# FFN tail: interleaving the last projection tiles and their residual adds with the top-k threshold search, and splitting the search's maximum into three parts

A Trainium2 kernel in raw Bass, reviewed for correctness before it was run.

## The reference

~~~python
import numpy as np
import jax
import jax.numpy as jnp
def _softmax(x, axis=-1):
    return jax.nn.softmax(x, axis=axis)
def _gelu(x):
    return jax.nn.gelu(x, approximate=True)
def _silu(x):
    return jax.nn.silu(x)
def _sigmoid(x):
    return jax.nn.sigmoid(x)
def _layernorm(x, axis=-1, eps=1e-05):
    m = jnp.mean(x, axis=axis, keepdims=True)
    v = jnp.var(x, axis=axis, keepdims=True)
    return (x - m) / jnp.sqrt(v + eps)
def _scatter_add(tgt, idx, src, axis=0):
    return tgt.at[idx].add(src)
def _segment_sum(src, seg, n):
    return jax.ops.segment_sum(src, seg, n)
kernel_name = 'mk_flamingo_gated_d1_seqx_r4_21a56a'
def setup_inputs(seed: int=0):
    np.random.seed(seed)
    _w = jnp.asarray
    def _rec_inputs():
        import jax
        import jax.numpy as jnp
        _rk = jax.random.key(seed)
        x = -0.0003929 + 0.9999 * jax.random.normal(jax.random.fold_in(_rk, 1), (2, 1024, 256), jnp.float32)
        _lenS = 1024 - jax.random.randint(jax.random.fold_in(_rk, 7), (2,), 0, max(1, 1024 // 4) + 1, jnp.int32)
        _lenS2 = 77 - jax.random.randint(jax.random.fold_in(_rk, 8), (2,), 0, max(1, 77 // 4) + 1, jnp.int32)
        _ctx_1024P = jax.random.normal(jax.random.fold_in(_rk, 11), (2, 16, 256), jnp.float32)
        _ctx_1024c = jax.random.dirichlet(jax.random.fold_in(_rk, 511), 0.3 * jnp.ones((16,), jnp.float32), (2, 77))
        _ctx_1024t = jnp.einsum('bsk,bkd->bsd', _ctx_1024c, _ctx_1024P)
        _ctx_1024t = _ctx_1024t * jax.lax.rsqrt(jnp.mean(jnp.square(_ctx_1024t)) + 1e-12) * 0.953939
        ctx_1024 = 0.000227908 + 0.99994 * (_ctx_1024t + 0.3 * jax.random.normal(jax.random.fold_in(_rk, 611), (2, 77, 256), jnp.float32))
        _g = jax.random.normal(jax.random.fold_in(_rk, 9001), (2, 1), jnp.float32)
        _g = jnp.sign(_g) * jnp.maximum(jnp.abs(_g), 1.0) + (_g == 0) * 1.0
        g_xattn = _g[0]
        g_ffn = _g[1]
        return (x, ctx_1024, g_xattn, g_ffn)
    x, ctx_1024, g_xattn, g_ffn = _rec_inputs()
    def _L0_xattn_setup():
        import jax, jax.numpy as jnp
        import numpy as np
        DIM = 256
        HEADS = 16
        HEAD_DIM = 64
        INNER = HEADS * HEAD_DIM
        SCALE = 8.0
        LN_EPS = 1e-05
        NORM_EPS = 1e-12
        def layer_norm(x, g, b):
            m = jnp.mean(x, axis=-1, keepdims=True)
            v = jnp.mean((x - m) ** 2, axis=-1, keepdims=True)
            return (x - m) * jax.lax.rsqrt(v + LN_EPS) * g + b
        def l2_normalize(x):
            n = jnp.sqrt(jnp.sum(x * x, axis=-1, keepdims=True))
            return x / jnp.maximum(n, NORM_EPS)
        key = jax.random.key(seed)
        ks = jax.random.split(key, 8)
        B, N, T = (4, 1024, 64)
        s = 0.02
        return {'x': jax.random.normal(ks[0], (B, N, DIM), jnp.float32), 'context': jax.random.normal(ks[1], (B, T, DIM), jnp.float32), 'Wq': jax.random.normal(ks[2], (DIM, INNER), jnp.float32) * s, 'Wkv': jax.random.normal(ks[3], (DIM, 2 * INNER), jnp.float32) * s, 'Wo': jax.random.normal(ks[4], (INNER, DIM), jnp.float32) * s, 'null_kv': jax.random.normal(ks[5], (2, HEAD_DIM), jnp.float32), 'q_scale': jnp.ones((HEAD_DIM,), jnp.float32), 'k_scale': jnp.ones((HEAD_DIM,), jnp.float32), 'ln_in_g': jnp.ones((DIM,), jnp.float32), 'ln_in_b': jnp.zeros((DIM,), jnp.float32), 'ln_ctx_g': jnp.ones((DIM,), jnp.float32), 'ln_ctx_b': jnp.zeros((DIM,), jnp.float32), 'ln_out_g': jnp.ones((DIM,), jnp.float32), 'ln_out_b': jnp.zeros((DIM,), jnp.float32)}
    _L0_xattn_all = _L0_xattn_setup()
    _L0_xattn_in = {k: v for k, v in _L0_xattn_all.items() if k in ('Wq', 'Wkv', 'Wo', 'null_kv', 'q_scale', 'k_scale', 'ln_in_g', 'ln_in_b', 'ln_ctx_g', 'ln_ctx_b', 'ln_out_g', 'ln_out_b')}
    del _L0_xattn_all
    def _L0_ffn_setup():
        import jax, jax.numpy as jnp
        import numpy as np
        N_EMBD = 256
        ITER_SIZE = 4 * N_EMBD
        FULL_SIZE = 3 * ITER_SIZE
        R = 0.7
        def _topk_mask(ck, k):
            probs = jax.nn.softmax(ck, axis=-1)
            _, idx = jax.lax.top_k(probs, k)
            b = jnp.arange(probs.shape[0])[:, None]
            return jnp.zeros_like(probs).at[b, idx].set(1.0)
        def _forward(x, Wm, Wp, Wc1, Wc2):
            B = x.shape[0]
            base = jnp.zeros((B, FULL_SIZE), x.dtype).at[:, :ITER_SIZE].set(1.0)
            def step(carry, _):
                xc, active, history, done = carry
                h = jnp.einsum('btc,fc->btf', xc, Wm) * active[:, None, :]
                h = jax.nn.relu(h)
                x_new = jnp.einsum('btf,cf->btc', h, Wp)
                pooled = x_new.mean(axis=1)
                ck = jnp.einsum('bd,fd->bf', jax.nn.relu(jnp.einsum('bc,dc->bd', pooled, Wc1)), Wc2)
                new_mask = _topk_mask(ck, ITER_SIZE)
                combined = jnp.clip(history + new_mask, 0.0, 1.0)
                novelty = (combined - history).sum(axis=1).mean() / ITER_SIZE
                done_next = jnp.logical_or(done, novelty < R)
                x_out = jnp.where(done, xc, x_new)
                active_out = jnp.where(done, active, new_mask)
                history_out = jnp.where(done, history, combined)
                return ((x_out, active_out, history_out, done_next), None)
            init = (x, base, base, jnp.array(False))
            (x_fin, _, _, _), _ = jax.lax.scan(step, init, None, length=3)
            return x_fin
        key = jax.random.key(seed)
        ks = jax.random.split(key, 5)
        B, T = (8, 256)
        s = 0.02
        return {'x': jax.random.normal(ks[0], (B, T, N_EMBD), jnp.float32), 'Wm': jax.random.normal(ks[1], (FULL_SIZE, N_EMBD), jnp.float32) * s, 'Wp': jax.random.normal(ks[2], (N_EMBD, FULL_SIZE), jnp.float32) * s, 'Wc1': jax.random.normal(ks[3], (N_EMBD // 4, N_EMBD), jnp.float32) * s, 'Wc2': jax.random.normal(ks[4], (FULL_SIZE, N_EMBD // 4), jnp.float32) * s}
    _L0_ffn_all = _L0_ffn_setup()
    _L0_ffn_in = {k: v for k, v in _L0_ffn_all.items() if k in ('Wm', 'Wp', 'Wc1', 'Wc2')}
    del _L0_ffn_all
    return {'x': x, 'ctx_1024': ctx_1024, 'g_xattn': g_xattn, 'g_ffn': g_ffn, 'L0_xattn_Wq': _L0_xattn_in['Wq'], 'L0_xattn_Wkv': _L0_xattn_in['Wkv'], 'L0_xattn_Wo': _L0_xattn_in['Wo'], 'L0_xattn_null_kv': _L0_xattn_in['null_kv'], 'L0_xattn_q_scale': _L0_xattn_in['q_scale'], 'L0_xattn_k_scale': _L0_xattn_in['k_scale'], 'L0_xattn_ln_in_g': _L0_xattn_in['ln_in_g'], 'L0_xattn_ln_in_b': _L0_xattn_in['ln_in_b'], 'L0_xattn_ln_ctx_g': _L0_xattn_in['ln_ctx_g'], 'L0_xattn_ln_ctx_b': _L0_xattn_in['ln_ctx_b'], 'L0_xattn_ln_out_g': _L0_xattn_in['ln_out_g'], 'L0_xattn_ln_out_b': _L0_xattn_in['ln_out_b'], 'L0_ffn_Wm': _L0_ffn_in['Wm'], 'L0_ffn_Wp': _L0_ffn_in['Wp'], 'L0_ffn_Wc1': _L0_ffn_in['Wc1'], 'L0_ffn_Wc2': _L0_ffn_in['Wc2']}
def reference(x, ctx_1024, g_xattn, g_ffn, L0_xattn_Wq, L0_xattn_Wkv, L0_xattn_Wo, L0_xattn_null_kv, L0_xattn_q_scale, L0_xattn_k_scale, L0_xattn_ln_in_g, L0_xattn_ln_in_b, L0_xattn_ln_ctx_g, L0_xattn_ln_ctx_b, L0_xattn_ln_out_g, L0_xattn_ln_out_b, L0_ffn_Wm, L0_ffn_Wp, L0_ffn_Wc1, L0_ffn_Wc2):
    import jax
    import jax.numpy as jnp
    def _L0_xattn_ref(x, context, Wq, Wkv, Wo, null_kv, q_scale, k_scale, ln_in_g, ln_in_b, ln_ctx_g, ln_ctx_b, ln_out_g, ln_out_b):
        import jax, jax.numpy as jnp
        import numpy as np
        DIM = 256
        HEADS = 16
        HEAD_DIM = 64
        INNER = HEADS * HEAD_DIM
        SCALE = 8.0
        LN_EPS = 1e-05
        NORM_EPS = 1e-12
        def layer_norm(x, g, b):
            m = jnp.mean(x, axis=-1, keepdims=True)
            v = jnp.mean((x - m) ** 2, axis=-1, keepdims=True)
            return (x - m) * jax.lax.rsqrt(v + LN_EPS) * g + b
        def l2_normalize(x):
            n = jnp.sqrt(jnp.sum(x * x, axis=-1, keepdims=True))
            return x / jnp.maximum(n, NORM_EPS)
        B, N, _ = x.shape
        T = context.shape[1]
        xn = layer_norm(x, ln_in_g, ln_in_b)
        cn = layer_norm(context, ln_ctx_g, ln_ctx_b)
        q = xn @ Wq
        kv = cn @ Wkv
        k, v = jnp.split(kv, 2, axis=-1)
        def split_heads(t):
            b, s, _ = t.shape
            return t.reshape(b, s, HEADS, HEAD_DIM).transpose(0, 2, 1, 3)
        q, k, v = (split_heads(q), split_heads(k), split_heads(v))
        nk = jnp.broadcast_to(null_kv[0], (B, HEADS, 1, HEAD_DIM))
        nv = jnp.broadcast_to(null_kv[1], (B, HEADS, 1, HEAD_DIM))
        k = jnp.concatenate([k, nk], axis=2)
        v = jnp.concatenate([v, nv], axis=2)
        q = l2_normalize(q) * q_scale
        k = l2_normalize(k) * k_scale
        scores = jnp.einsum('bhid,bhkd->bhik', q, k) * SCALE
        attn = jax.nn.softmax(scores, axis=-1)
        out = jnp.einsum('bhik,bhkd->bhid', attn, v)
        out = out.transpose(0, 2, 1, 3).reshape(B, N, INNER)
        out = out @ Wo
        return layer_norm(out, ln_out_g, ln_out_b)
    def _L0_ffn_ref(x, Wm, Wp, Wc1, Wc2):
        import jax, jax.numpy as jnp
        import numpy as np
        N_EMBD = 256
        ITER_SIZE = 4 * N_EMBD
        FULL_SIZE = 3 * ITER_SIZE
        R = 0.7
        def _topk_mask(ck, k):
            probs = jax.nn.softmax(ck, axis=-1)
            _, idx = jax.lax.top_k(probs, k)
            b = jnp.arange(probs.shape[0])[:, None]
            return jnp.zeros_like(probs).at[b, idx].set(1.0)
        def _forward(x, Wm, Wp, Wc1, Wc2):
            B = x.shape[0]
            base = jnp.zeros((B, FULL_SIZE), x.dtype).at[:, :ITER_SIZE].set(1.0)
            def step(carry, _):
                xc, active, history, done = carry
                h = jnp.einsum('btc,fc->btf', xc, Wm) * active[:, None, :]
                h = jax.nn.relu(h)
                x_new = jnp.einsum('btf,cf->btc', h, Wp)
                pooled = x_new.mean(axis=1)
                ck = jnp.einsum('bd,fd->bf', jax.nn.relu(jnp.einsum('bc,dc->bd', pooled, Wc1)), Wc2)
                new_mask = _topk_mask(ck, ITER_SIZE)
                combined = jnp.clip(history + new_mask, 0.0, 1.0)
                novelty = (combined - history).sum(axis=1).mean() / ITER_SIZE
                done_next = jnp.logical_or(done, novelty < R)
                x_out = jnp.where(done, xc, x_new)
                active_out = jnp.where(done, active, new_mask)
                history_out = jnp.where(done, history, combined)
                return ((x_out, active_out, history_out, done_next), None)
            init = (x, base, base, jnp.array(False))
            (x_fin, _, _, _), _ = jax.lax.scan(step, init, None, length=3)
            return x_fin
        return _forward(x, Wm, Wp, Wc1, Wc2)
    x = x + jnp.tanh(g_xattn[0]) * _L0_xattn_ref(_layernorm(x, axis=-1), ctx_1024, L0_xattn_Wq, L0_xattn_Wkv, L0_xattn_Wo, L0_xattn_null_kv, L0_xattn_q_scale, L0_xattn_k_scale, L0_xattn_ln_in_g, L0_xattn_ln_in_b, L0_xattn_ln_ctx_g, L0_xattn_ln_ctx_b, L0_xattn_ln_out_g, L0_xattn_ln_out_b)
    x = x + jnp.tanh(g_ffn[0]) * _L0_ffn_ref(_layernorm(x, axis=-1), L0_ffn_Wm, L0_ffn_Wp, L0_ffn_Wc1, L0_ffn_Wc2)
    return x
_drawn_inputs = setup_inputs
def setup_inputs(seed=0):
    import zlib
    import numpy as np
    out = dict(_drawn_inputs(seed))
    spreads = {'L0_xattn_q_scale': (1.0, 0.2),
     'L0_xattn_k_scale': (1.0, 0.2),
     'L0_xattn_ln_in_g': (1.0, 0.2),
     'L0_xattn_ln_in_b': (0.0, 0.31),
     'L0_xattn_ln_ctx_g': (1.0, 0.2),
     'L0_xattn_ln_ctx_b': (0.0, 0.1),
     'L0_xattn_ln_out_g': (1.0, 0.2),
     'L0_xattn_ln_out_b': (0.0, 0.1)}
    factors = {}
    for name, (base, spread) in spreads.items():
        noise = np.random.default_rng([zlib.crc32(name.encode()), seed]).standard_normal(out[name].shape)
        drawn = base * np.exp(spread * noise) if base else spread * noise
        out[name] = jnp.asarray(drawn.astype(out[name].dtype))
    for name, factor in factors.items():
        out[name] = (out[name] * factor).astype(out[name].dtype)
    return out
~~~

## The kernel before

This version passed the check below.

Parts that the change does not touch are left out, as marked.

~~~python
from contextlib import ExitStack
import concourse.bass as bass
from concourse import mybir
F32 = mybir.dt.float32
F32R = mybir.dt.float32r
I32 = mybir.dt.int32
ALU = mybir.AluOpType
ACT = mybir.ActivationFunctionType
AX = mybir.AxisListType
P = 128
HEADS, HD = 16, 64
SCALE = 8.0
LN_EPS = 1e-5
NORM_EPS = 1e-12
R = 0.7
RSQRT_GUESS = float(0x5F3759DF)
SPREAD = 64
class Chain:
    def __init__(self, eng, sem):
        self.eng, self.sem, self.n = eng, sem, 0
    def put(self, instruction):
        self.n += 1
        instruction.then_inc(self.sem, 1)
    def do(self, instruction):
        self.put(instruction)
        self.eng.wait_ge(self.sem, self.n)
def rsqrt(dve, do, y, v, t):
    yi = y.bitcast(I32)
    do(dve.tensor_scalar(yi, v.bitcast(I32), 1, None, ALU.arith_shift_right))
    do(dve.tensor_scalar(yi, yi, -1.0, RSQRT_GUESS, ALU.mult, ALU.add))
    for _ in range(3):
# ... lines 32 to 34 left out
def flamingo_block(nc, x, ctx_in, g_xattn, g_ffn, Wq, Wkv, Wo, null_kv, q_scale, k_scale,
                   ln_in_g, ln_in_b, ln_ctx_g, ln_ctx_b, ln_out_g, ln_out_b,
                   WmT, WpT, Wc1T, Wc2T, out):
    B, N, D = x.shape
    J = ctx_in.shape[1]
    KEYS = J + 1
    PACK = HEADS * KEYS
    KT = (PACK + P - 1) // P
    PAIRS = HEADS // 2
    INNER = HEADS * HD
    TILES = B * N // P
    CT = 4
    CW = CT * P
    CH = TILES // CT
    CPB = CH // B
    DK = D // P
    FULL = WmT.shape[1]
    ITER = FULL // 3
    FT = ITER // P
    FTF = FULL // P
    HID = Wc1T.shape[1]
    PAIRW = 2 * KEYS
    PADW = P + PAIRW + P
    WIN = 256
    QT = 2
    QW = QT * P
    QC = TILES // QT
    QPB = QC // B
    QG = PAIRS // 2
    NEW_MAX = R * ITER * B
# ... lines 65 to 69 left out
    with es:
        def sem(name):
            return es.enter_context(nc.semaphore(name))
        LO = 16512
        END = nc.sbuf_usable_end
        top = [LO]
        def place(name, shape, dt, offset=None):
            nbytes = 4
            for s in shape[1:]:
                nbytes *= s
            nbytes = (nbytes + 31) // 32 * 32
            if offset is None:
                offset = top[0]
                top[0] += nbytes
# ... lines 84 to 86 left out
        es.enter_context(nc.sbuf_tensor("fence", [P, (END - LO) // 4 - 8], F32))
# ... lines 88 to 95 left out
        G = place("G", [P, D], F32)
        TB = place("TB", [P, D], F32)
# ... lines 98 to 112 left out
        E = place("E", [P, 2, KT * P], F32)
# ... lines 114 to 134 left out
        o_raw = top[0]
        wm_raw = place("wm_raw", [P, DK, ITER], F32)
        o_wp = top[0]
        wp_raw = place("wp_raw", [P, FT, D], F32)
        Wo_s = place("Wo_s", [P, PAIRS, D], F32, o_raw)
        VB = place("VB", [P, PAIRS, PADW], F32, o_xc)
        VC = place("VC", [P, PAIRS, J], F32, o_xc + PAIRS * PADW * 4)
# ... lines 142 to 149 left out
        cz = place("cz", [J, B, D], F32, o_u)
        Wmh = place("Wmh", [P, DK, ITER], F32R, o_wq)
        Wml = place("Wml", [P, DK, ITER], F32R, o_wq + DK * ITER * 4)
        Wph = place("Wph", [P, FT, D], F32R, o_q)
        Wpl = place("Wpl", [P, FT, D], F32R, o_q + FT * D * 4)
        hw = FT * CW * 4
        hh = [place("hh0", [P, FT, CW], F32R, o_vw), place("hh1", [P, FT, CW], F32R, o_q + hw)]
        hl = [place("hl0", [P, FT, CW], F32R, o_vw + hw), place("hl1", [P, FT, CW], F32R, o_q + 2 * hw)]
        assert 2 * FT * D * 4 <= hw and o_vw + 2 * hw <= o_wq and o_q + 3 * hw <= o_z
        zF = place("zF", [P, CT, D], F32, o_sq)
        w_c2 = place("w_c2", [HID, FULL], F32, o_xc - FULL * 4)
# ... lines 161 to 164 left out
        yo = place("yo", [P, 2, CT, D], F32, o_raw)
        ck = place("ck", [P, FULL], F32, o_vw + 2 * hw)
        over = place("over", [P, FULL], F32, o_vw + 2 * hw + FULL * 4)
        assert o_vw + 2 * hw + 2 * FULL * 4 <= o_wq + 2 * DK * ITER * 4
        ps = es.enter_context(nc.psum_tensor("ps", [P, 8, 512], F32))
        BQ = 0
        BX = 1
        BS = (2, 3, 4)
        BT = (5, 6)
        BV = 7
        BH = (0, 1, 5, 6)
        BY = (2, 7)
        BC = (3, 4)
        BCF = ((0, 1), (0, 1), (3, 4), (3, 4))
# ... lines 179 to 187 left out
        in_gb = cols("in_gb", 2 * DK).rearrange("p (a k) -> p a k", a=2)
        cx_gb = cols("cx_gb", 2 * DK).rearrange("p (a k) -> p a k", a=2)
        sc2 = cols("sc2", 2)
        qk = cols("qk", 1)
        nv = cols("nv", 1)
        st_a = cols("st_a", 6 * B).rearrange("p (b s) -> p b s", b=B)
        mv_a = cols("mv_a", 2 * B).rearrange("p (b s) -> p b s", b=B)
        nw_a = cols("nw_a", 3 * B).rearrange("p (s b) -> p s b", b=B)
        st_n = cols("st_n", 18).rearrange("p (n s) -> p n s", n=3)
        mv_n = cols("mv_n", 12).rearrange("p (q n s) -> p q n s", q=2, n=3)
        var_n = cols("var_n", 6).rearrange("p (q n) -> p q n", q=2)
        rs_n = cols("rs_n", 3 * (TILES + 3)).rearrange("p (t n) -> p t n", n=3)
        nb_n = cols("nb_n", 3 * (TILES + 3)).rearrange("p (t n) -> p t n", n=3)
        rt_n = cols("rt_n", 6).rearrange("p (q n) -> p q n", q=2)
        rs_f, nb_f = (a[:, 3:, 2] for a in (rs_n, nb_n))
        st_z = cols("st_z", 6 * CT).rearrange("p (k s) -> p k s", k=CT)
        mv_z = cols("mv_z", 2 * CT).rearrange("p (k s) -> p k s", k=CT)
        nw_z = cols("nw_z", 3 * CT).rearrange("p (s k) -> p s k", s=3)
        rq = cols("rq", QT * HEADS)
        rqv = cols("rqv", QT * HEADS)
        rqt = cols("rqt", QT * HEADS)
        den = cols("den", 2 * HEADS).rearrange("p (a h) -> p a h", a=2)
        rden = cols("rden", 2 * HEADS).rearrange("p (a h) -> p a h", a=2)
        kss = cols("kss", B * HEADS)[0:KEYS]
        krk = cols("krk", B * HEADS)[0:KEYS]
        krt = cols("krt", B * HEADS)[0:KEYS]
        hs = cols("hs", FT * CH).rearrange("p (j c) -> p j c", j=FT)
        hb = cols("hb", FT * B).rearrange("p (j b) -> p j b", j=FT)
        plT = cols("plT", DK * B).rearrange("p (k b) -> p k b", k=DK)
        srch = cols("srch", 16)
        assert used[0] <= 624, used[0]
        g_at = [o_kb]
        def later(name, shape, dt=F32):
            nbytes = 4
            for s in shape[1:]:
                nbytes *= s
            nbytes = (nbytes + 31) // 32 * 32
            g_at[0] += nbytes
            assert g_at[0] <= o_z, name
            return place(name, shape, dt, g_at[0] - nbytes)
        TOK = CH * CW
        gx = later("gx", [P, DK, TOK])
        gn = later("gn", [P, DK, TOK])
        ghm = later("ghm", [P, CH, CW])
        gwm = later("gwm", [P, DK, P])
        gwp = later("gwp", [P, D])
        grow = later("grow", [P, FULL])
        gtmp = later("gtmp", [P, FULL])
        geq = later("geq", [P, FULL])
        gidx = later("gidx", [P, FULL])
        gidx_i = later("gidx_i", [P, FULL], I32)
        gfid = later("gfid", [P, FTF])
        gfid_i = later("gfid_i", [P, FTF], I32)
        gones = later("gones", [P, P])
        gr = later("gr", [HID, B, P])
        gmask = later("gmask", [P, 4, B, FTF])
        g_act, g_hist, g_new, g_comb = (gmask[:, a].rearrange("p b j -> p (b j)") for a in range(4))
        gdiff = later("gdiff", [P, B * FTF])
        gck = later("gck", [P, FTF])
        grank = later("grank", [P, 2, FTF])
        gs = later("gs", [P, 32])
        gout = later("gout", [P, 2, CT, D])
        x_in = [sem(f"x_in{c}") for c in range(CH)]
        gate_in, wq_in, wk_in, wv_in, wo_in, ctx_dma, par_in, nullk_in, wm_in, wc_in = map(
            sem, ("gate_in", "wq_in", "wk_in", "wv_in", "wo_in", "ctx_dma", "par_in", "nullk_in", "wm_in", "wc_in"))
        y_out = [sem(f"y_out{c}") for c in range(CH)]
        consts = sem("consts")
# ... lines 255 to 274 left out
        pe_kT, kb_hi, kb_lo, pe_v, vb_ready, vb_again, nullv_put, pe_vwp, vw_hi, vw_lo = map(
            sem, ("pe_kT", "kb_hi", "kb_lo", "pe_v", "vb_ready", "vb_again", "nullv_put", "pe_vwp", "vw_hi", "vw_lo"))
        search_pe, search_dve, ck_copied, flag_ready = map(
            sem, ("search_pe", "search_dve", "ck_copied", "flag_ready"))
        g_w, g_h, g_relu, g_y, g_add, g_small, g_pe, g_copy, g_iota, g_out, g_sum, g_z, g_turn = map(
            sem, ("g_w", "g_h", "g_relu", "g_y", "g_add", "g_small", "g_pe", "g_copy", "g_iota", "g_out", "g_sum",
                  "g_z", "g_turn"))
        G_PE = 1 + 2 * B + 1
        G_SMALL = 2 + B + 3
        held = sem("held")
        g_out2 = [sem(f"g_out{c}") for c in range(CH)]
        VG = [(0, 3), (3, 3), (6, 2)]
        VBK = (BS[0], BS[1], BV)
        VWJ = [(b, m) for b in range(B) for m in range(0, KT, 2)]
        VWN = len(VWJ) // B
        VW_BANK = [(BV, BS[2])[n % 2] if n < VWN else BQ for n in range(len(VWJ))]
        VW_STEP = {2 + n: VWN + n for n in range(VWN)}
        PG = [(k0, min(k0 + 4, KT)) for k0 in range(0, KT, 4)]
# ... lines 293 to 296 left out
        VW_AT = {n: t for t, n in VW_STEP.items()}
# ... lines 298 to 304 left out
        def general_dve(dve):
# ... lines 306 to 329 left out
            K = 24 + 4 * B * FTF
            with dve.Fori(0, 3) as s:
# ... lines 332 to 346 left out
                dve.wait_ge(g_add, CH * (s * FTF + FTF) + CH)
                do(dve.tensor_reduce(gp, gn[:, :, :].rearrange("p k (b t) -> p (k b) t", b=B), AX.X, ALU.add))
                dve.tensor_scalar(gp, gp, 1.0 / N, None, ALU.mult).then_inc(g_small, 1)
                dve.wait_ge(g_pe, s * G_PE + 1)
                for b in range(B):
                    do(dve.tensor_scalar(gr[:, b, :], ps[0:HID, 7, b:b + 1].to_broadcast([HID, P]), 0.0, None,
                                         ALU.max))
                dve.sem_inc(g_small, 1)
                for b in range(B):
# ... lines 356 to 359 left out
                    with dve.Fori(0, FTF) as j:
# ... lines 361 to 363 left out
                        mine = gck[:, bass.ds(j, 1)]
                        link(dve.tensor_scalar(gtmp[:, :], grow[:, :], mine, None, ALU.is_gt, ALU.add,
                                               accum_out=gs[:, 16:17]), 1)
                        link(dve.tensor_scalar(geq[:, :], grow[:, :], mine, None, ALU.is_equal), 2)
                        link(dve.scalar_tensor_tensor(gtmp[:, :], gidx[:, :], gfid[:, bass.ds(j, 1)], geq[:, :],
                                                      ALU.is_lt, ALU.mult, accum_out=gs[:, 17:18]), 3)
                        link(dve.tensor_tensor(grank[:, 0, bass.ds(j, 1)], gs[:, 16:17], gs[:, 17:18], ALU.add), 4)
                    at[0] += 4 * FTF
                    do(dve.tensor_scalar(gmask[:, 2, b, :], grank[:, 0, :], ITER - 0.5, None, ALU.is_lt))
                    dve.sem_inc(g_small, 1)
                do(dve.tensor_tensor(g_comb, g_hist, g_new, ALU.max))
                do(dve.tensor_tensor(gdiff[:, :], g_comb, g_hist, ALU.subtract))
                do(dve.tensor_reduce(nn, gdiff[:, :], AX.X, ALU.add))
                dve.sem_inc(g_small, 1)
                dve.wait_ge(g_pe, s * G_PE + G_PE)
                do(dve.tensor_scalar(more, done, -1.0, 1.0, ALU.mult, ALU.add))
                do(dve.tensor_scalar(gn[:, :, :], gn[:, :, :], more, None, ALU.mult))
                do(dve.scalar_tensor_tensor(gx[:, :, :], gx[:, :, :], done, gn[:, :, :], ALU.mult, ALU.add))
                for old, new in ((g_act, g_new), (g_hist, g_comb)):
                    do(dve.tensor_scalar(new, new, more, None, ALU.mult))
                    do(dve.scalar_tensor_tensor(old, old, done, new, ALU.mult, ALU.add))
                do(dve.tensor_scalar(nov, ps[:, 7, 0:1], NEW_MAX, None, ALU.is_lt))
                do(dve.tensor_tensor(done, done, nov, ALU.max))
                while at[0] < 2 + K:
                    do(dve.memset(gs[:, 31:32], 0.0))
# ... lines 389 to 396 left out
        def _(sp):
# ... lines 398 to 408 left out
            sp.wait_ge(pe_vwp, len(VWJ))
            sp.dma_start(wm_raw[:, :, :], wm_v[:, :, 0:ITER]).then_inc(wm_in, 16)
            sp.wait_ge(pe_xT, QC)
            with nc.allow_non_contiguous_dma(reason="rows of 256 bytes"):
                sp.dma_start(w_c1[:, :, :], Wc1T.rearrange("(k p) h -> p k h", p=P)).then_inc(wc_in, 16)
            sp.wait_ge(x1_ready, TILES)
            sp.wait_ge(pe_q, QC * QG)
            sp.dma_start(w_c2[:, :], Wc2T).then_inc(wc_in, 16)
            for c in range(CH):
                sp.wait_ge(y_ready, CT * c + CT)
# ... lines 419 to 437 left out
        def _(pool):
# ... lines 439 to 509 left out
            gx = tg[:, 0:1]
            pool.tensor_scalar(G[:, :], G[:, :], gx, None, ALU.mult).then_inc(g_done, 1)
            pool.tensor_scalar(TB[:, :], TB[:, :], gx, None, ALU.mult).then_inc(g_done, 1)
            pool.wait_ge(g_done, 2)
            for t in steps:
# ... lines 515 to 536 left out
        def _(act):
# ... lines 538 to 762 left out
            for f in range(CH):
# ... lines 764 to 767 left out
                for j in range(FT):
                    n = FT * f + j
                    act.wait_ge(pe_h, n + 1)
                    act.activation(hh[f % 2][:, j, :], ps[:, BH[n % 4], :], ACT.Relu,
                                   accum_out=hs[:, j, f:f + 1]).then_inc(h_hi, 1)
                    if j == 1 and f in (1, 2):
                        xc_high(f + 1)
            act.wait_ge(search_pe, 4)
            act.wait_ge(h_lo, FT * CH)
            act.activation(ck[:, 0:1024], ps[:, 0:2, :].rearrange("p b n -> p (b n)"), ACT.Copy).then_inc(ck_copied, 1)
            act.activation(ck[:, 1024:2048], ps[:, 5:7, :].rearrange("p b n -> p (b n)"), ACT.Copy).then_inc(ck_copied, 1)
            act.activation(ck[:, 2048:3072], ps[:, 3:5, :].rearrange("p b n -> p (b n)"), ACT.Copy).then_inc(ck_copied, 1)
            act.wait_ge(flag_ready, 1)
            go = act.value_load(flag[0:1, 0:1])
# ... lines 782 to 797 left out
        def _(dve):
            chain = Chain(dve, dve_chain)
            do, put = chain.do, chain.put
            def first_norm(c):
# ... lines 802 to 804 left out
                for k in range(CT):
                    (put if k < CT - 1 else do)(dve.bn_aggr(mv_z[:, k, :], st_z[:, k, :]))
                do(dve.tensor_scalar(nw_z[:, 0, :], mv_z[:, :, 1], 1.0 + LN_EPS, LN_EPS * LN_EPS, ALU.mult, ALU.add))
                rsqrt(dve, do, nw_z[:, 1, :], nw_z[:, 0, :], nw_z[:, 2, :])
# ... lines 809 to 835 left out
            def read_sums(c):
                if c >= QC:
                    return
                dve.wait_ge(pe_rT, c + 1)
                dve.tensor_scalar(rqv, ps[:, BX, 0:QT * HEADS], NORM_EPS * NORM_EPS, None,
                                  ALU.max).then_inc(sums_read, 1)
            def query_norms(c):
                if c >= QC:
# ... lines 844 to 848 left out
            def scale_scores(t, g):
                if t >= TILES:
                    return
                n = 4 * t + g
                if t % QT == 0 and g == 0:
                    dve.wait_ge(rq_ready, t // QT + 1)
                dve.wait_ge(pe_scores, n + 1)
# ... lines 856 to 860 left out
            def sum_exps(t):
# ... lines 862 to 864 left out
                do(dve.tensor_reduce(den[:, t % 2, :], E[:, t % 2, 0:PACK].rearrange("p (h j) -> p h j", h=HEADS),
                                     AX.X, ALU.add))
                dve.reciprocal(rden[:, t % 2, :], den[:, t % 2, :]).then_inc(den_ready, 1)
            def stats(t, n):
# ... lines 869 to 882 left out
            def variances(t):
                n0, n1 = norms(t)
                par = t % 2
                if n0 == 0:
                    ins = dve.tensor_scalar(var_n[:, par, 0:1], mv_n[:, par, 0, 1:2], 1.0 + LN_EPS, LN_EPS * LN_EPS,
                                            ALU.mult, ALU.add)
                    if n1 == 1:
                        ins.then_inc(var_ready, 1)
                m0 = max(n0, 1)
                if n1 > m0:
                    dve.tensor_scalar(var_n[:, par, m0:n1], mv_n[:, par, m0:n1, 1], LN_EPS, None,
                                      ALU.add).then_inc(var_ready, 1)
            def inverse_roots(t):
# ... lines 896 to 918 left out
            def context():
                dve.wait_ge(ctx_dma, 16)
                for b in range(B):
                    (put if b < B - 1 else do)(dve.bn_stats(st_a[0:J, b, :], cx[:, b, :]))
                for b in range(B):
                    (put if b < B - 1 else do)(dve.bn_aggr(mv_a[0:J, b, :], st_a[0:J, b, :]))
                do(dve.tensor_scalar(nw_a[0:J, 0, :], mv_a[0:J, :, 1], LN_EPS, None, ALU.add))
                rsqrt(dve, do, nw_a[0:J, 1, :], nw_a[0:J, 0, :], nw_a[0:J, 2, :])
                for b in range(B):
# ... lines 928 to 945 left out
            def key_norms():
                for b in range(B):
                    dve.wait_ge(k_squared, b + 1)
                    (put if b < B - 1 else do)(dve.tensor_reduce(
                        krt[:, HEADS * b:HEADS * b + HEADS], ksq[:, b, :].rearrange("p (h d) -> p h d", d=HD),
                        AX.X, ALU.add))
                dve.tensor_scalar(kss, krt, NORM_EPS * NORM_EPS, None, ALU.max).then_inc(kss_ready, 1)
            def scale_keys():
                dve.wait_ge(kr_guess, 1)
# ... lines 955 to 972 left out
            def values_low(n):
                if n is None:
                    return
                b, m = VWJ[n]
# ... lines 977 to 1034 left out
                    sum_exps(t)
                    stats(t, 0)
                    stats(t, 2)
                    variances(t)
                    inverse_roots(t)
                    values_low(VW_STEP.get(t))
                    copy_sums(c)
                    read_sums(c)
                    query_norms(c)
                if t == TILES - 2:
                    dve.wait_ge(wmp_hi, DK)
                    for h in range(DK):
                        dve.tensor_tensor(Wml[:, h, :], wm_raw[:, h, :], Wmh[:, h, :].bitcast(F32),
                                          ALU.subtract).then_inc(wmp_lo, 1)
                if t == TILES - 1:
                    dve.wait_ge(wmp_hi, DK + 2)
                    for h in range(2):
                        dve.tensor_tensor(Wpl[:, 4 * h:4 * h + 4, :], wp_raw[:, 4 * h:4 * h + 4, :],
                                          Wph[:, 4 * h:4 * h + 4, :].bitcast(F32), ALU.subtract).then_inc(wmp_lo, 1)
                    xc_low(0)
                if t == TILES:
                    xc_low(1)
            def h_low(f):
                for j in range(FT):
                    n = FT * f + j
                    dve.wait_ge(h_hi, n + 1)
                    dve.scalar_tensor_tensor(hl[f % 2][:, j, :], ps[:, BH[n % 4], :], 0.0,
                                             hh[f % 2][:, j, :].bitcast(F32), ALU.max, ALU.subtract).then_inc(h_lo, 1)
                    if j == 1 and f in (1, 2):
                        xc_low(f + 1)
            def add_ffn(f):
                if f >= 2:
                    dve.wait_ge(y_out[f - 2], 16)
                for k in range(CT):
                    t = CT * f + k
                    dve.wait_ge(pe_y, t + 1)
                    dve.scalar_tensor_tensor(yo[:, f % 2, k, :], ps[:, BY[t % 2], 0:D], tg[:, 1:2],
                                             resid[:, t, :], ALU.mult, ALU.add).then_inc(y_ready, 1)
            h_low(0)
            add_ffn(0)
            h_low(1)
            add_ffn(1)
            h_low(2)
            h_low(3)
            dve.tensor_reduce(hb[:, :, :], hs[:, :, :].rearrange("p j (b c) -> p j b c", b=B), AX.X,
                              ALU.add).then_inc(search_dve, 1)
            add_ffn(2)
            bm, lo, w, pid, thr, cnt, ind, c_old, c_new, short = (srch[:, n:n + 1] for n in range(10))
            dve.wait_ge(search_pe, 1)
            dve.tensor_scalar(pooled[:, :], ps[0:B, BC[0], 0:D], 1.0 / N, None, ALU.mult).then_inc(search_dve, 1)
            dve.wait_ge(search_pe, 2)
            dve.tensor_copy(plT[:, :, :].rearrange("p k b -> p (k b)"), ps[:, BC[1], 0:DK * B]).then_inc(search_dve, 1)
            dve.wait_ge(search_pe, 3)
            for b in range(B):
                dve.tensor_scalar(rT[:, HD * b:HD * b + HD], ps[0:HID, BC[0], b:b + 1].to_broadcast([HID, HD]),
                                  0.0, None, ALU.max).then_inc(search_dve, 1)
            add_ffn(3)
            dve.wait_ge(g_iota, 1)
            do(dve.tensor_copy(pid, part_i[:, :]))
            do(dve.tensor_scalar(thr, pid, SPREAD - 0.5, -float(SPREAD), ALU.is_gt, ALU.mult))
            do(dve.scalar_tensor_tensor(pid, pid, 1.0, thr, ALU.add, ALU.add))
            dve.wait_ge(ck_copied, 3)
            do(dve.tensor_reduce(bm, ck[:, :], AX.X, ALU.max, apply_absolute_value=True))
            do(dve.tensor_scalar(lo, bm, -1.01, -1e-30, ALU.mult, ALU.add))
            do(dve.tensor_scalar(w, bm, 2.02 / SPREAD, 2e-30 / SPREAD, ALU.mult, ALU.add))
            for n in range(2):
                do(dve.tensor_scalar(thr, pid, w, lo, ALU.mult, ALU.add))
                do(dve.tensor_scalar(over[:, :], ck[:, :], thr, None, ALU.is_gt, ALU.add, accum_out=cnt))
                dve.tensor_scalar(ind, cnt, ITER - 0.5, None, ALU.is_gt).then_inc(search_dve, 1)
                dve.wait_ge(search_pe, 5 + n)
                do(dve.tensor_scalar(lo, ps[:, BC[0], 0:1], w, lo, ALU.mult, ALU.add))
                do(dve.tensor_scalar(w, w, 1.0 / SPREAD, None, ALU.mult))
            do(dve.tensor_scalar(over[:, 0:ITER], ck[:, 0:ITER], lo, None, ALU.is_gt, ALU.add, accum_out=c_old))
            do(dve.tensor_scalar(over[:, ITER:FULL], ck[:, ITER:FULL], lo, None, ALU.is_gt, ALU.add, accum_out=c_new))
            do(dve.tensor_tensor(cnt, c_old, c_new, ALU.add))
            dve.tensor_scalar(short, cnt, ITER - 0.5, None, ALU.is_lt).then_inc(search_dve, 1)
            dve.wait_ge(search_pe, 7)
            do(dve.tensor_copy(srch[0:1, 10:12], ps[0:1, BC[1], 0:2]))
            do(dve.tensor_scalar(srch[0:1, 12:13], srch[0:1, 11:12], float(FULL), srch[0:1, 10:11],
                                 ALU.mult, ALU.add))
            dve.tensor_scalar(flag[:, :], srch[0:1, 12:13], NEW_MAX, None, ALU.is_gt).then_inc(flag_ready, 1)
            dve.wait_ge(flag_ready, 1)
            go = dve.value_load(flag[0:1, 0:1])
            with dve.If(go > 0):
                general_dve(dve)
            with dve.Else():
                dve.nop()
        @block.tensor
        def _(pe):
            def three(dst, lh, ll, rh, rl, first, last):
                pe.matmul(dst, lh, rh, start=first, stop=False)
                pe.matmul(dst, lh, rl, start=False, stop=False)
                return pe.matmul(dst, ll, rh, start=False, stop=last)
            def turn_x(c):
                if c >= QC:
                    return
                pe.wait_ge(z_ready, QT * c + QT)
                if c:
                    pe.wait_ge(sums_read, c)
                for h in range(DK):
                    for k in range(QT):
                        at = QW * h + P * k
                        mm = pe.transpose(ps[:, BX, at:at + P], z[:, (QT * c + k) % CT, P * h:P * h + P], ident[:, :])
                mm.then_inc(pe_xT, 1)
            def queries(n):
                if n >= QC * QG:
                    return
# ... lines 1142 to 1147 left out
                before = QT * (c - 1) + g // 2 - 1
                if g % 2 == 0 and before in VW_STEP:
                    pe.wait_ge(vw_lo, VW_STEP[before] + 1)
                for i in range(2):
# ... lines 1152 to 1202 left out
            def key_turns():
                for b in range(B):
                    pe.wait_ge(khat_ready, b + 1)
                    for i in range(PAIRS):
                        if b and i % 4 == 0:
                            pe.wait_ge(kb_lo, 2 * (i // 4) + 2)
                        pe.transpose(ps[:, BT[i // 4], KEYS * (i % 4):KEYS * (i % 4) + KEYS],
                                     kn[:, b, P * i:P * i + P], ident[0:KEYS, 0:KEYS]).then_inc(pe_kT, 1)
            def values_times_wo(n):
                if n is None:
                    return
                b, m = VWJ[n]
# ... lines 1215 to 1224 left out
                for r in range(2):
                    lo, hi = P * (m + r), min(P * (m + r) + P, PACK)
                    over = [i for i in range(PAIRS) if PAIRW * i < hi and PAIRW * (i + 1) > lo]
                    for i in over:
                        at = P + lo - PAIRW * i
                        mm = pe.matmul(ps[:, VW_BANK[n], D * r:D * r + D], VB[:, i, at:at + P],
                                       Wo_s[:, i, :], start=i == over[0], stop=i == over[-1])
                mm.then_inc(pe_vwp, 1)
            def scores(t, g):
# ... lines 1234 to 1240 left out
                elif n == 2:
                    pe.wait_ge(vw_lo, VWN)
                if t % QT == 0 and g == 0:
                    pe.wait_ge(q_hi, QG * c + QG)
                    pe.wait_ge(q_lo, QG * c + QG)
                if n == 0:
                    pe.wait_ge(kb_lo, 4 * B)
                for i in range(2):
# ... lines 1249 to 1252 left out
                    mm = three(ps[:, BS[n % 3], PAIRW * i:PAIRW * i + WIN], qh[c % 2][:, pair, tile],
                               ql[c % 2][:, pair, tile], KBh[:, w], KBl[:, w], True, True)
                mm.then_inc(pe_scores, 1)
            def attend(s, g):
                if s < 0:
                    return
                b = s // CT // CPB
                if s % (TILES // B) == 0 and g == 0:
                    pe.wait_ge(vw_lo, (b + 1) * VWN)
                if s and g == 0:
                    pe.wait_ge(o_copied, s)
                pe.wait_ge(p_hi, len(PG) * s + g + 1)
# ... lines 1265 to 1270 left out
            def turn_probs(s, g):
# ... lines 1272 to 1274 left out
                if g == 0:
                    pe.wait_ge(normed, s + 1)
                if s < 2 and g == 0:
                    pe.wait_ge(zeroed, 4)
                if n >= 2:
# ... lines 1280 to 1344 left out
                    scores(t, 2)
                    queries(nxt + 1)
                    scores(t, 3)
                    turn_probs(t - 1, 2)
                    attend(t - 1, 0)
                    sums(nxt)
                    attend(t - 1, 1)
                    attend(t - 1, 2)
                    values_times_wo(VW_STEP.get(t))
                    sums(nxt + 1)
                    turn_sums(c)
                if t >= TILES - 1:
                    turn_ffn_in(t - TILES + 1)
            def hidden(f):
                if f == 0:
                    pe.wait_ge(wmp_lo, DK)
                pe.wait_ge(xc_hi, DK * (f + 1))
                pe.wait_ge(xc_lo, DK * (f + 1))
                for j in range(FT):
                    n = FT * f + j
                    if n >= 4:
                        pe.wait_ge(h_lo, n - 3)
                    else:
                        pe.wait_ge(p_lo, len(PG) * TILES)
                        pe.wait_ge(xc_lo, 2 * DK)
                    for k in range(DK):
                        w = slice(P * j, P * j + P)
                        mm = three(ps[:, BH[n % 4], :], Wmh[:, k, w], Wml[:, k, w],
                                   xch[:, f % 2, k, :], xcl[:, f % 2, k, :], k == 0, k == DK - 1)
                    mm.then_inc(pe_h, 1)
            def project(f):
                if f == 0:
                    pe.wait_ge(wmp_lo, DK + 2)
                    pe.wait_ge(o_copied, TILES)
                for k in range(CT):
                    t = CT * f + k
                    if t >= 2:
                        pe.wait_ge(y_ready, t - 1)
                    for j in range(FT):
                        pe.wait_ge(h_lo, FT * f + j + 1)
                        w = slice(P * k, P * k + P)
                        mm = three(ps[:, BY[t % 2], 0:D], hh[f % 2][:, j, w], hl[f % 2][:, j, w],
                                   Wph[:, j, :], Wpl[:, j, :], j == 0, j == FT - 1)
                    mm.then_inc(pe_y, 1)
            hidden(0)
            project(0)
            turn_ffn_in(2)
            hidden(1)
            project(1)
            turn_ffn_in(3)
            hidden(2)
            hidden(3)
            project(2)
            pe.wait_ge(search_dve, 1)
            pe.wait_ge(wc_in, 32)
            for j in range(FT):
                mm = pe.matmul(ps[0:B, BC[0], 0:D], hb[:, j, :], wp_raw[:, j, :], start=j == 0, stop=j == FT - 1)
            mm.then_inc(search_pe, 1)
            pe.wait_ge(search_dve, 2)
            for k in range(DK):
                mm = pe.transpose(ps[:, BC[1], B * k:B * k + B], pooled[:, P * k:P * k + P], ident[0:B, 0:B])
            mm.then_inc(search_pe, 1)
            pe.wait_ge(search_dve, 3)
            for k in range(DK):
                mm = pe.matmul(ps[0:HID, BC[0], 0:B], w_c1[:, k, :], plT[:, k, :], start=k == 0, stop=k == DK - 1)
            mm.then_inc(search_pe, 1)
            pe.wait_ge(search_dve, 3 + B)
            for j, bank in enumerate((0, 1, 5, 6, 3, 4)):
                mm = pe.matmul(ps[:, bank, :], rT[:, :], w_c2[:, 512 * j:512 * j + 512], start=True, stop=True)
            mm.then_inc(search_pe, 1)
            project(3)
            for n in range(2):
                pe.wait_ge(search_dve, 4 + B + n)
                pe.matmul(ps[:, BC[0], 0:1], ones_b[:, :], srch[:, 6:7], start=True, stop=True).then_inc(search_pe, 1)
            pe.wait_ge(search_dve, 6 + B)
            for n in range(2):
                for h in range(B):
                    mm = pe.matmul(ps[0:1, BC[1], n:n + 1], ident[:, HD * h:HD * h + 1], srch[:, 8 + n:9 + n],
                                   start=h == 0, stop=h == B - 1)
            mm.then_inc(search_pe, 1)
            pe.wait_ge(flag_ready, 1)
            go = pe.value_load(flag[0:1, 0:1])
            with pe.If(go > 0):
                for t in range(TILES):
                    pe.wait_ge(g_z, 2 * t + 1)
                    for k in range(DK):
                        mm = pe.transpose(ps[:, t % 2, P * k:P * k + P], zF[:, 0, P * k:P * k + P], ident[:, :])
                    mm.then_inc(g_turn, 1)
                with pe.Fori(0, 3) as s:
                    pe.wait_ge(g_small, s * G_SMALL + 1)
                    pe.sem_inc(held, 1)
                    with pe.Fori(0, FTF) as j:
                        n0 = CH * (s * FTF + j)
                        pe.wait_ge(g_w, (s * FTF + j) * 32 + 32)
                        pe.wait_ge(g_relu, n0 + CH)
                        for c in range(CH):
                            for k in range(DK):
                                mm = pe.matmul(ps[:, c, :], gwm[:, k, :], gx[:, k, CW * c:CW * c + CW],
                                               start=k == 0, stop=k == DK - 1)
                            mm.then_inc(g_h, 1)
                        for c in range(CH):
                            pe.wait_ge(g_relu, n0 + CH + c + 1)
                            pe.wait_ge(g_add, n0 + CH + c - 1)
                            for k in range(DK):
                                mm = pe.matmul(ps[:, 4 + 2 * (c % 2) + k, :], gwp[:, P * k:P * k + P], ghm[:, c, :],
                                               start=True, stop=True)
                            mm.then_inc(g_y, 1)
                    pe.wait_ge(g_small, s * G_SMALL + 2)
# ... lines 1453 to 1457 left out
                    for b in range(B):
                        if b:
                            pe.wait_ge(g_small, s * G_SMALL + 3 + b)
                        for j in range(6):
                            mm = pe.matmul(ps[:, j, :], gr[:, b, :], w_c2[:, 512 * j:512 * j + 512],
                                           start=True, stop=True)
                        mm.then_inc(g_pe, 1)
                        pe.wait_ge(g_copy, s * B + b + 1)
# ... lines 1466 to 1469 left out
                    pe.wait_ge(g_small, s * G_SMALL + 4 + B)
                    pe.matmul(ps[:, 7, 0:1], gones[:, :], gs[:, 3:4], start=True, stop=True).then_inc(g_pe, 1)
                pe.wait_ge(g_small, 3 * G_SMALL + 1)
                for t in range(TILES):
# ... lines 1474 to 1480 left out
_INS = ["x", "ctx_1024", "g_xattn", "g_ffn", "L0_xattn_Wq", "L0_xattn_Wkv", "L0_xattn_Wo", "L0_xattn_null_kv",
# ... lines 1482 to 1484 left out
def kernel(**inputs):
# ... lines 1486 to 1491 left out
    for name in _INS:
# ... lines 1493 to 1497 left out
        args.append(nc.dram_tensor(f"in_{name}_dram", a.shape, _mybir.dt.from_np(a.dtype), kind="ExternalInput").ap())
    shape = inputs["x"].shape
    args.append(nc.dram_tensor("out_0_dram", shape, _mybir.dt.float32, kind="ExternalOutput").ap())
# ... lines 1501 to 1504 left out
~~~

## The change

The change hides the latency of the serial threshold search behind the FFN work that remains. `project` and `add_ffn` take a list of tiles, so single output tiles can be placed between the search's PE/DVE handshakes. The absolute maximum of `ck` is taken in three 1024-column parts as each ScalarE copy lands, stored in `cmax` and then reduced to `bm`. Some `do` calls become `put` so that independent vector instructions need not wait for each other.

~~~diff
--- before.py
+++ after.py
@@ -214,8 +214,9 @@
         hs = cols("hs", FT * CH).rearrange("p (j c) -> p j c", j=FT)
         hb = cols("hb", FT * B).rearrange("p (j b) -> p j b", j=FT)
         plT = cols("plT", DK * B).rearrange("p (k b) -> p k b", k=DK)
         srch = cols("srch", 16)
+        cmax = cols("cmax", 3)
         assert used[0] <= 624, used[0]
         g_at = [o_kb]
         def later(name, shape, dt=F32):
             nbytes = 4
@@ -1061,12 +1062,12 @@
                     dve.scalar_tensor_tensor(hl[f % 2][:, j, :], ps[:, BH[n % 4], :], 0.0,
                                              hh[f % 2][:, j, :].bitcast(F32), ALU.max, ALU.subtract).then_inc(h_lo, 1)
                     if j == 1 and f in (1, 2):
                         xc_low(f + 1)
-            def add_ffn(f):
-                if f >= 2:
+            def add_ffn(f, tiles=range(CT)):
+                if f >= 2 and 0 in tiles:
                     dve.wait_ge(y_out[f - 2], 16)
-                for k in range(CT):
+                for k in tiles:
                     t = CT * f + k
                     dve.wait_ge(pe_y, t + 1)
                     dve.scalar_tensor_tensor(yo[:, f % 2, k, :], ps[:, BY[t % 2], 0:D], tg[:, 1:2],
                                              resid[:, t, :], ALU.mult, ALU.add).then_inc(y_ready, 1)
@@ -1077,38 +1078,45 @@
             h_low(2)
             h_low(3)
             dve.tensor_reduce(hb[:, :, :], hs[:, :, :].rearrange("p j (b c) -> p j b c", b=B), AX.X,
                               ALU.add).then_inc(search_dve, 1)
-            add_ffn(2)
+            add_ffn(2, [0])
             bm, lo, w, pid, thr, cnt, ind, c_old, c_new, short = (srch[:, n:n + 1] for n in range(10))
             dve.wait_ge(search_pe, 1)
             dve.tensor_scalar(pooled[:, :], ps[0:B, BC[0], 0:D], 1.0 / N, None, ALU.mult).then_inc(search_dve, 1)
+            add_ffn(2, [1])
             dve.wait_ge(search_pe, 2)
             dve.tensor_copy(plT[:, :, :].rearrange("p k b -> p (k b)"), ps[:, BC[1], 0:DK * B]).then_inc(search_dve, 1)
             dve.wait_ge(search_pe, 3)
             for b in range(B):
                 dve.tensor_scalar(rT[:, HD * b:HD * b + HD], ps[0:HID, BC[0], b:b + 1].to_broadcast([HID, HD]),
                                   0.0, None, ALU.max).then_inc(search_dve, 1)
-            add_ffn(3)
             dve.wait_ge(g_iota, 1)
             do(dve.tensor_copy(pid, part_i[:, :]))
             do(dve.tensor_scalar(thr, pid, SPREAD - 0.5, -float(SPREAD), ALU.is_gt, ALU.mult))
             do(dve.scalar_tensor_tensor(pid, pid, 1.0, thr, ALU.add, ALU.add))
-            dve.wait_ge(ck_copied, 3)
-            do(dve.tensor_reduce(bm, ck[:, :], AX.X, ALU.max, apply_absolute_value=True))
-            do(dve.tensor_scalar(lo, bm, -1.01, -1e-30, ALU.mult, ALU.add))
+            add_ffn(2, [2, 3])
+            for n in range(3):
+                dve.wait_ge(ck_copied, n + 1)
+                put(dve.tensor_reduce(cmax[:, n:n + 1], ck[:, ITER * n:ITER * n + ITER], AX.X, ALU.max,
+                                      apply_absolute_value=True))
+            add_ffn(3, [0])
+            do(dve.tensor_reduce(bm, cmax, AX.X, ALU.max))
+            put(dve.tensor_scalar(lo, bm, -1.01, -1e-30, ALU.mult, ALU.add))
             do(dve.tensor_scalar(w, bm, 2.02 / SPREAD, 2e-30 / SPREAD, ALU.mult, ALU.add))
             for n in range(2):
                 do(dve.tensor_scalar(thr, pid, w, lo, ALU.mult, ALU.add))
                 do(dve.tensor_scalar(over[:, :], ck[:, :], thr, None, ALU.is_gt, ALU.add, accum_out=cnt))
                 dve.tensor_scalar(ind, cnt, ITER - 0.5, None, ALU.is_gt).then_inc(search_dve, 1)
+                add_ffn(3, [n + 1])
                 dve.wait_ge(search_pe, 5 + n)
                 do(dve.tensor_scalar(lo, ps[:, BC[0], 0:1], w, lo, ALU.mult, ALU.add))
                 do(dve.tensor_scalar(w, w, 1.0 / SPREAD, None, ALU.mult))
-            do(dve.tensor_scalar(over[:, 0:ITER], ck[:, 0:ITER], lo, None, ALU.is_gt, ALU.add, accum_out=c_old))
+            put(dve.tensor_scalar(over[:, 0:ITER], ck[:, 0:ITER], lo, None, ALU.is_gt, ALU.add, accum_out=c_old))
             do(dve.tensor_scalar(over[:, ITER:FULL], ck[:, ITER:FULL], lo, None, ALU.is_gt, ALU.add, accum_out=c_new))
             do(dve.tensor_tensor(cnt, c_old, c_new, ALU.add))
             dve.tensor_scalar(short, cnt, ITER - 0.5, None, ALU.is_lt).then_inc(search_dve, 1)
+            add_ffn(3, [3])
             dve.wait_ge(search_pe, 7)
             do(dve.tensor_copy(srch[0:1, 10:12], ps[0:1, BC[1], 0:2]))
             do(dve.tensor_scalar(srch[0:1, 12:13], srch[0:1, 11:12], float(FULL), srch[0:1, 10:11],
                                  ALU.mult, ALU.add))
@@ -1371,13 +1379,13 @@
                         w = slice(P * j, P * j + P)
                         mm = three(ps[:, BH[n % 4], :], Wmh[:, k, w], Wml[:, k, w],
                                    xch[:, f % 2, k, :], xcl[:, f % 2, k, :], k == 0, k == DK - 1)
                     mm.then_inc(pe_h, 1)
-            def project(f):
+            def project(f, tiles=range(CT)):
                 if f == 0:
                     pe.wait_ge(wmp_lo, DK + 2)
                     pe.wait_ge(o_copied, TILES)
-                for k in range(CT):
+                for k in tiles:
                     t = CT * f + k
                     if t >= 2:
                         pe.wait_ge(y_ready, t - 1)
                     for j in range(FT):
@@ -1393,30 +1401,34 @@
             project(1)
             turn_ffn_in(3)
             hidden(2)
             hidden(3)
-            project(2)
+            project(2, [0])
             pe.wait_ge(search_dve, 1)
-            pe.wait_ge(wc_in, 32)
             for j in range(FT):
                 mm = pe.matmul(ps[0:B, BC[0], 0:D], hb[:, j, :], wp_raw[:, j, :], start=j == 0, stop=j == FT - 1)
             mm.then_inc(search_pe, 1)
+            project(2, [1])
             pe.wait_ge(search_dve, 2)
             for k in range(DK):
                 mm = pe.transpose(ps[:, BC[1], B * k:B * k + B], pooled[:, P * k:P * k + P], ident[0:B, 0:B])
             mm.then_inc(search_pe, 1)
             pe.wait_ge(search_dve, 3)
+            pe.wait_ge(wc_in, 32)
             for k in range(DK):
                 mm = pe.matmul(ps[0:HID, BC[0], 0:B], w_c1[:, k, :], plT[:, k, :], start=k == 0, stop=k == DK - 1)
             mm.then_inc(search_pe, 1)
             pe.wait_ge(search_dve, 3 + B)
             for j, bank in enumerate((0, 1, 5, 6, 3, 4)):
                 mm = pe.matmul(ps[:, bank, :], rT[:, :], w_c2[:, 512 * j:512 * j + 512], start=True, stop=True)
             mm.then_inc(search_pe, 1)
-            project(3)
+            project(2, [2, 3])
             for n in range(2):
+                project(3, [n])
                 pe.wait_ge(search_dve, 4 + B + n)
+                pe.wait_ge(ck_copied, 3)
                 pe.matmul(ps[:, BC[0], 0:1], ones_b[:, :], srch[:, 6:7], start=True, stop=True).then_inc(search_pe, 1)
+            project(3, [2, 3])
             pe.wait_ge(search_dve, 6 + B)
             for n in range(2):
                 for h in range(B):
                     mm = pe.matmul(ps[0:1, BC[1], n:n + 1], ident[:, HD * h:HD * h + 1], srch[:, 8 + n:9 + n],
~~~

## The check

The check is the build for the chip, then a run in the instruction-level simulator with its race detector on. The run must end, and the outputs must be finite and agree with the reference within bounds. The ways it can end:

A. it passes
B. a data race: two accesses to the same memory (SBUF, PSUM or DRAM) that nothing orders, a PSUM bank conflict among them
C. a semaphore race: a wait that different increments can meet, or an increment or clear that is not ordered with a wait and can change what the wait sees
D. deadlock or hang: instructions wait on each other for ever, whether the build finds the cycle, the simulator stops, or the run times out
E. NaN or inf turns up in an output or on the way
F. wrong values: finite, but they differ from the reference by more than the check allows
G. a read of memory that was never written or still holds another tile's data, or an access out of bounds
H. the build refuses the kernel: no space, an operand or instruction that the hardware rules do not allow, or a check of the builder such as low-precision accumulation
I. the chip stops the program with an error

## The review, before the run

Sizes: TILES=16, CT=4, CH=4, B=2, DK=2, FT=8, ITER=1024, FULL=3072.

**Handshake counts.** `search_dve` still rises to 1 (`hb`), 2 (`pooled`), 3 (`plT`), 5 (`rT`), 6 and 7 (`ind`), 8 (`short`). PE waits for 1, 2, 3, 5, 6, 7, 8. `search_pe` rises to 7 with matching DVE waits. Safe.

**Deadlock.** `project` for tile t waits `y_ready >= t-1`, and `add_ffn` for t waits `pe_y >= t+1`.
- Tiles 8 and 9 need `y_ready` 7 and 8, both from `add_ffn(1)`.
- Tiles 10 and 11 need 9 and 10, which DVE supplies before `search_pe` 2.
- Tile 12 needs 11, supplied by `add_ffn(2, [2, 3])`, which does not wait for tile 12.
- Inside the loop, DVE raises `search_dve` to 6 before waiting for tile 13. PE answers with `search_pe` 5 and then projects tile 13, which needs only 12.
- Tiles 14 and 15 need 13 and 14, both already given.
- `short` is raised before `add_ffn(3, [3])`.

No cycle.

**PSUM.** Projections use banks 2 and 7, search results use 3 and 4, and the `ck` product uses 0, 1, 5, 6, 3, 4. The matmul into `BC[0]` overwrites bank 3 after ScalarE has copied it. `pe.wait_ge(ck_copied, 3)` orders this directly, and DVE's own `ck_copied` waits order it transitively.

**SBUF overlays.** `ck` and `over` lie over the end of `VWl`, last read by `attend`, and over `Wmh`/`Wml`, last read by `hidden(3)`, both before any search matmul. `over` is now written while `project(3)` runs, but that reads `hh1`, `hl1`, `Wph` and `Wpl` from the `o_q` region. `yo` covers `wm_raw` (8192 bytes each), not `wp_raw`. `y_out[f-2]` is still awaited before the first tile of each group. Safe.

**Moved `wc_in`.** It now precedes the first use of `w_c1`. `wp_raw` is covered by PE's earlier `wmp_lo` wait. Safe.

**Space.** The visible `cols` requests sum to 558, so 561 with `cmax`, under 624. The helper's body is not shown, so a small doubt remains.

**Numerics.** The maximum of three absolute maxima equals the old value, and the three slices match the three ScalarE copies.

**Same-engine order on DVE.** `Chain.do` waits after its own instruction; `Chain.put` does not wait at all.
- `put(lo)` then `do(w)`: both only read `bm`, and the wait covers both before `thr` reads them. Safe.
- `put` for `c_old` then `do` for `c_new`: disjoint outputs, and the wait precedes `cnt`. Safe.
- All three reductions into `cmax` use `put`. Then comes `add_ffn(3, [0])`, then `do(dve.tensor_reduce(bm, cmax, AX.X, ALU.max))`. No wait on `dve_chain` stands between the writes and this read; the `do` waits only after reading.

Could another wait cover the `cmax` case? `ck_copied` comes from ScalarE and says nothing of the `cmax` writes. `y_out[1]` follows `y_ready` 8. `pe_y >= 13` comes from PE, which had waited only for `y_ready >= 11`, raised by tile 10 before the first `cmax` write. So no chain of semaphores runs from the `cmax` writes to their read.

The Trainium skill's page "VectorE: DVE Perf Modes" says the pipeline flush does not make a same-engine read-after-write safe. It also reports that one intervening vector instruction hid the stale read in measurement, and the tile-12 add is such an instruction. That is timing, not a semaphore edge.

The surrounding code never visibly relies on it. `context()` and `key_norms()` use `(put if b < B - 1 else do)`, closing each group before its reader. A race detector that follows semaphores should report `cmax`. Making the third reduction a `do`, or waiting for the chain count after `add_ffn(3, [0])`, would close it.

**Least trust:** the read of `cmax` into `bm`. The remaining hope for a pass is a detector that accepts program order on one engine.

Chances: A 20%, B 73%, C 1%, D 1%, E 1%, F 1%, G 1%, H 2%, I 0%.
Forecast: B

## The result

The version failed with a data race.

~~~text
RaceCondition: Single-core race (core 0)
READ(small_53) without proper synchronization with prior op WRITE(small_53) which is DVE instruction #565, but this READ is only synchronized with DVE instructions through #563.
Prior Instruction I-2673 : DVE TensorReduce wait:S[ck_copied]>=1 out=[dt.float32@small_53_set+562:[[624, 128], [1, 1]]] in=[dt.float32@ck_111_set:[[3072, 128], [1, 1024]]] op=AluOpType.max axis=AxisListType.X apply_absolute_value=True  update:S[dve_chain]++1
Current Instruction I-2681 : DVE TensorReduce out=[dt.float32@small_53_set+546:[[624, 128], [1, 1]]] in=[dt.float32@small_53_set+562:[[624, 128], [1, 3]]] op=AluOpType.max axis=AxisListType.X  update:S[dve_chain]++1
~~~

## The repair

A later version passed the same check. Against the failing version:

~~~diff
--- before.py
+++ after.py
@@ -1091,19 +1091,19 @@
                 dve.tensor_scalar(rT[:, HD * b:HD * b + HD], ps[0:HID, BC[0], b:b + 1].to_broadcast([HID, HD]),
                                   0.0, None, ALU.max).then_inc(search_dve, 1)
             dve.wait_ge(g_iota, 1)
             do(dve.tensor_copy(pid, part_i[:, :]))
             do(dve.tensor_scalar(thr, pid, SPREAD - 0.5, -float(SPREAD), ALU.is_gt, ALU.mult))
             do(dve.scalar_tensor_tensor(pid, pid, 1.0, thr, ALU.add, ALU.add))
             add_ffn(2, [2, 3])
             for n in range(3):
                 dve.wait_ge(ck_copied, n + 1)
-                put(dve.tensor_reduce(cmax[:, n:n + 1], ck[:, ITER * n:ITER * n + ITER], AX.X, ALU.max,
+                (put if n < 2 else do)(dve.tensor_reduce(cmax[:, n:n + 1], ck[:, ITER * n:ITER * n + ITER], AX.X, ALU.max,
                                       apply_absolute_value=True))
             add_ffn(3, [0])
             do(dve.tensor_reduce(bm, cmax, AX.X, ALU.max))
             put(dve.tensor_scalar(lo, bm, -1.01, -1e-30, ALU.mult, ALU.add))
             do(dve.tensor_scalar(w, bm, 2.02 / SPREAD, 2e-30 / SPREAD, ALU.mult, ALU.add))
             for n in range(2):
                 do(dve.tensor_scalar(thr, pid, w, lo, ALU.mult, ALU.add))
                 do(dve.tensor_scalar(over[:, :], ck[:, :], thr, None, ALU.is_gt, ALU.add, accum_out=cnt))
                 dve.tensor_scalar(ind, cnt, ITER - 0.5, None, ALU.is_gt).then_inc(search_dve, 1)
~~~

## Why

**The fault.** The change splits one maximum over `ck` into three. All three parts are issued with `put`:

`put(dve.tensor_reduce(cmax[:, n:n + 1], ck[:, ITER * n:ITER * n + ITER], AX.X, ALU.max,`

`put` only attaches an increment of `dve_chain`. Then `add_ffn(3, [0])` runs, and next comes the reader:

`do(dve.tensor_reduce(bm, cmax, AX.X, ALU.max))`

`do` calls `wait_ge` after its own instruction, so it protects later readers of `bm`. It does nothing for this read of `cmax`. No wait on `dve_chain` stands between the three writes and the read.

**The message against the code.** I-2673 waits for `ck_copied` at 1 and writes one column at offset 562 of `small_53`. That is trip n=0 of the loop, writing `cmax[:, 0:1]`. I-2681 reads three columns from 562 and writes offset 546. `srch` is 16 columns wide and directly precedes `cmax`, so 546 is `bm`.

From I-2673 to I-2681 the code counts out exactly:
- the wait and reduction of n=1;
- the wait and reduction of n=2;
- the waits on `y_out[1]` and `pe_y`;
- the tile 12 add;
- the reduction into `bm`.

None of these waits can prove the reductions finished. `ck_copied` is raised by ScalarE. The wait on `y_out[1]` is for an output DMA, and it says nothing of `cmax`. `pe_y` at 13 comes from tile 12 of `project`, which had waited for `y_ready` at t - 1 = 11. The eleventh `y_ready` increment is the tile 10 add.

The phrase "only synchronized with DVE instructions through #563" fits this. If waits are not counted in that numbering, the reduction of n=0 is #565, the tile 11 add #564 and the tile 10 add #563. The message does not identify #563, so this is a matching count and not a printed fact.

Only column 0 is reported. By the code, columns 1 and 2 were just as unordered.

**The repair.** One expression changes: `(put if n < 2 else do)(dve.tensor_reduce(cmax[:, n:n + 1], ...`. After the third reduction the engine now waits until `dve_chain` reaches `chain.n`. That value includes the increments of the two earlier `put` calls, so all three writes have completed before the tile 12 add and the read of `cmax` into `bm`.

This is a cure and not a silencing: the missing completion wait is now there, and nothing was hidden from the detector. It is the same form that `context()` and `key_norms()` already use, a group of `put` closed by a `do`.

**What had no part in it.** The repair leaves everything else as the change made it, and that version passed:
- `put` for `lo`, which shares only the input `bm` with the following `do` for `w`;
- `put` for `c_old`, closed by the `do` for `c_new` before `cnt` reads both;
- the interleaving of `add_ffn` and `project`;
- the moved `wc_in` wait and the added `pe.wait_ge(ck_copied, 3)`;
- the space for `cmax`, which ends at column 565 of 624.

**Not settled.** No run shows whether the failing version would have given right values with the detector off.

## On a chip

It could do harm: the Trainium skill's page "VectorE: DVE Perf Modes" says the pipeline flush does not make a same-engine read-after-write safe, and a stale `cmax` could give a wrong `bm`, from which the search range is derived. The same page reports that one intervening vector instruction removed the stale read in its measurements, and the tile 12 add stands between the last reduction and the read, so wrong values may well not appear. No chip run of this kernel is shown.

## The review in hindsight

The review named the fault and the letter. The deciding step was reading the two methods of `Chain` literally: "the `do` waits only after reading". From there it asked whether any other wait could cover the read.

It followed each candidate back to its source and found that PE "had waited only for `y_ready >= 11`, raised by tile 10 before the first `cmax` write". That agrees with the "#563" in the message, on a count that leaves out waits.

It also separated the harmful `put` from the two harmless ones, for `lo` and `c_old`. The repaired version keeps both and passed. The first of the two fixes it suggested, making the third reduction a `do`, is the one applied.

Its column total of 561 is 4 below the 565 that the message's offsets give. It had marked that sum as uncertain because the helper's body is left out, and the conclusion was unaffected.

## What to carry to other kernels

When a change splits one instruction into several that feed a combining step, check that a completion wait stands between the last partial write and the combining read, even when all run on one engine. A helper that waits after its own instruction protects the next reader, not its own inputs. A wait placed in between orders the read only if the increment that satisfies it follows the completion of the write in question, so trace each wait back to that increment. Where a group of unwaited writes on one engine is closed with one waited write, check that its wait value counts every increment of that semaphore up to and including the closing write's own.
